# A change to a kernel

A Trainium2 kernel in Tile. Each change is traced through the code before it is run; then its result is given, and at the end why.

## The inputs

The reference program's inputs, by name, type and shape:

~~~text
r_token_idx: int32 [16384, 32]
r_mh1_idx: int32 [16384, 20]
r_mh2_idx: int32 [16384, 20]
r_mh3_idx: int32 [16384, 20]
r_oh1_idx: int32 [16384]
r_oh2_idx: int32 [16384]
r_oh3_idx: int32 [16384]
r_oh4_idx: int32 [16384]
L0_rec_word_emb: float32 [50000, 300]
L0_rec_emb_mh1: float32 [1000, 64]
L0_rec_emb_mh2: float32 [5000, 64]
L0_rec_emb_mh3: float32 [10000, 64]
L0_rec_emb_oh1: float32 [100, 64]
L0_rec_emb_oh2: float32 [50, 64]
L0_rec_emb_oh3: float32 [20, 64]
L0_rec_emb_oh4: float32 [1000, 64]
L0_rec_wide_mh1: float32 [1000, 1]
L0_rec_wide_mh2: float32 [5000, 1]
L0_rec_wide_mh3: float32 [10000, 1]
L0_rec_wide_oh1: float32 [100, 1]
L0_rec_wide_oh2: float32 [50, 1]
L0_rec_wide_oh3: float32 [20, 1]
L0_rec_wide_oh4: float32 [1000, 1]
L0_rec_W1: float32 [748, 1024]
L0_rec_b1: float32 [1024]
L0_rec_W2: float32 [1024, 512]
L0_rec_b2: float32 [512]
L0_rec_W3: float32 [512, 256]
L0_rec_b3: float32 [256]
L0_rec_Wd: float32 [256, 1]
L0_rec_bd: float32 [1]
~~~

## The kernel

This version passes the check below.

~~~python
from contextlib import ExitStack
import concourse.bass as bass
import concourse.tile as tile
from concourse import mybir
from concourse.masks import make_identity
from concourse._compat import with_exitstack
F32 = mybir.dt.float32
F16 = mybir.dt.float16
BF16 = mybir.dt.bfloat16
I32 = mybir.dt.int32
U32 = mybir.dt.uint32
AF = mybir.ActivationFunctionType
ALU = mybir.AluOpType
AX = mybir.AxisListType
P = 128
N_TOK, TOK_D = 32, 300
N_MH, EMB = 20, 64
ROW = EMB + 1
D1, D2, D3 = 1024, 512, 256
PAIR = 2
BLOCK = PAIR * P
ROWS_S = N_MH + 1
GS = 6
GROUPS = 22
GP = GS * ROWS_S
TAIL = P - (GROUPS - 1) * GS
V = {1: 1000, 2: 5000, 3: 10000}
PARTNER = {1: ("oh3", 20), 2: ("oh1", 100), 3: ("oh2", 50)}
NL = {t: -(-(V[t] + PARTNER[t][1]) // P) for t in V}
BATCHES = {3: [2] * 11, 2: [4] * 5 + [2], 1: [8, 8, 6]}
PER_BANK = {3: 1, 2: 2, 1: 8}
G_O4 = TOK_D
G_W = TOK_D + EMB
G_E = G_W + 4
G_COLS = G_E + 6 * EMB
SLOT = {"e1": 0, "e2": 1, "e3": 2, "o1": 3, "o2": 4, "o3": 5}
PLACES = {3: ("e3", "o2"), 2: ("e2", "o1"), 1: ("e1", "o3")}
TOK_GROUP = 4
IDX_TILES = 2
TOKIDX_TILES = 8
def merge(main, side):
    tm = sum(w for w, _ in main) or 1.0
    ts = sum(w for w, _ in side) or 1.0
    i = j = 0
    am = as_ = 0.0
    while i < len(main) or j < len(side):
        if j >= len(side) or (i < len(main) and am / tm <= as_ / ts):
            am += main[i][0]
            main[i][1]()
            i += 1
        else:
            as_ += side[j][0]
            side[j][1]()
            j += 1
@with_exitstack
def kernel_body(
    ctx: ExitStack,
    tc: tile.TileContext,
    idx_tok: bass.AP,
    idx_mh: bass.AP,
    cst: bass.AP,
    off: bass.AP,
    word: bass.AP,
    oh4: bass.AP,
    tab1: bass.AP,
    tab2: bass.AP,
    tab3: bass.AP,
    tabo: bass.AP,
    w1: bass.AP,
    b1: bass.AP,
    w2: bass.AP,
    b2: bass.AP,
    w3: bass.AP,
    b3: bass.AP,
    wd: bass.AP,
    bd: bass.AP,
    out: bass.AP,
):
    nc = tc.nc
    NT = out.shape[0] // P
    issued = {}
    def keep(ins):
        prev = issued.get(ins.ins.engine)
        if prev is not None:
            tc.add_manual_dep(
                ins.ins,
                prev.name,
                mybir.DependencyInfo(mybir.DependencyClass.NoSync, mybir.DependencyReason.DATA),
                reason="issue order",
            )
        issued[ins.ins.engine] = ins.ins
        return ins
    M1, M2 = D1 // P, D2 // P
    const = ctx.enter_context(tc.tile_pool(name="const", bufs=1))
    idxp = ctx.enter_context(tc.tile_pool(name="idx", bufs=2))
    tmpp = ctx.enter_context(tc.tile_pool(name="tmp", bufs=1))
    tokp = ctx.enter_context(tc.tile_pool(name="tok", bufs=5))
    gp = ctx.enter_context(tc.tile_pool(name="g", bufs=4))
    hotp = ctx.enter_context(tc.tile_pool(name="hot", bufs=3))
    cntp = ctx.enter_context(tc.tile_pool(name="cnt", bufs=1))
    ps_c = ctx.enter_context(tc.tile_pool(name="ps_c", bufs=3, space=bass.MemoryType.PSUM))
    ps_s = ctx.enter_context(tc.tile_pool(name="ps_s", bufs=2, space=bass.MemoryType.PSUM))
    ps_t = ctx.enter_context(tc.tile_pool(name="ps_t", bufs=1, space=bass.MemoryType.PSUM))
    ps_h = ctx.enter_context(tc.tile_pool(name="ps_h", bufs=2, space=bass.MemoryType.PSUM))
    chunk_rows = [
        [(0, 128)],
        [(128, 256)],
        [(256, 300), (684, 748)],
        [(300, 428)],
        [(428, 556)],
        [(556, 684)],
    ]
    chunk_k = [sum(b - a for a, b in rows) for rows in chunk_rows]
    NK = len(chunk_rows)
    tok_tiles = {}
    def tok_index(i):
        q = i // TOKIDX_TILES
        if q not in tok_tiles:
            n = min(TOKIDX_TILES, NT - q * TOKIDX_TILES)
            it = idxp.tile([P, TOKIDX_TILES, N_TOK + 1], I32, name="it")
            nc.sync.dma_start(
                out=it[:, :n, :], in_=idx_tok[:, q * TOKIDX_TILES : q * TOKIDX_TILES + n, :]
            )
            tok_tiles[q] = it
        return tok_tiles[q][:, i % TOKIDX_TILES, :].bitcast(U32)
    tok_index(0)
    cst_sb = const.tile([P, 5], F32, name="cst_sb")
    nc.sync.dma_start(out=cst_sb, in_=cst)
    off_sb = const.tile([P, IDX_TILES * 3 * GROUPS], I32, name="off_sb")
    nc.sync.dma_start(out=off_sb, in_=off)
    n_iota = NL[3] * GS
    iota_i = tmpp.tile([P, n_iota], I32, name="iota_i")
    nc.gpsimd.iota(iota_i, pattern=[[1, n_iota]], base=0, channel_multiplier=0)
    iota = const.tile([P, n_iota], F16, name="iota")
    keep(nc.vector.tensor_copy(iota, iota_i))
    ident = const.tile([P, P], F32, name="ident")
    make_identity(nc, ident)
    mh_tiles = {}
    def mh_index(i):
        q = i // IDX_TILES
        if q not in mh_tiles:
            shape = [GP, IDX_TILES, 3, GROUPS]
            raw = tmpp.tile(shape, I32, name="raw")
            nc.sync.dma_start(out=raw, in_=idx_mh[:, q * IDX_TILES : (q + 1) * IDX_TILES])
            v = tmpp.tile(shape, I32, name="v")
            n = IDX_TILES * 3 * GROUPS
            keep(nc.vector.tensor_tensor(
                v.rearrange("p a b c -> p (a b c)"),
                raw.rearrange("p a b c -> p (a b c)"),
                off_sb[:GP],
                ALU.add,
            ))
            hl = tmpp.tile([GP, 2, n], I32, name="hl")
            vf = v.rearrange("p a b c -> p (a b c)")
            keep(nc.vector.tensor_scalar(hl[:, 0, :], vf, P - 1, None, ALU.bitwise_and))
            keep(nc.vector.tensor_scalar(hl[:, 1, :], vf, 7, None, ALU.logical_shift_right))
            hl16 = idxp.tile([GP, 2, n, 2], F16, name="hl16")
            keep(nc.vector.tensor_copy(hl16[:, 0], hl[:, 0, :].unsqueeze(2).to_broadcast([GP, n, 2])))
            keep(nc.vector.tensor_scalar(
                hl16[:, 1],
                hl[:, 1, :].unsqueeze(2).to_broadcast([GP, n, 2]),
                float(GS),
                cst_sb[:GP, 0:1],
                ALU.mult,
                ALU.add,
            ))
            mh_tiles[q] = hl16.rearrange("p k (a b c) e -> p k a b c e", a=IDX_TILES, b=3)
        return mh_tiles[q][:, :, i % IDX_TILES]
    mh_index(0)
    tabs, tabo_sb = {}, const.tile([P, 3, 3, EMB], BF16, name="tabo_sb")
    for t in (3, 2, 1):
        tabs[t] = const.tile([P, NL[t], 3 * ROW], BF16, name=f"tab{t}_sb")
    def split(dst3, src):
        keep(nc.scalar.activation(dst3(0), src, AF.Copy))
        keep(nc.vector.tensor_tensor(src, src, dst3(0), ALU.subtract))
        keep(nc.scalar.activation(dst3(1), src, AF.Copy))
        keep(nc.vector.tensor_tensor(dst3(2), src, dst3(1), ALU.subtract))
    CH = 10
    with tc.tile_pool(name="stage", bufs=4) as stp:
        for t, src in ((3, tab3), (2, tab2), (1, tab1)):
            for c in range(0, NL[t], CH):
                n = min(CH, NL[t] - c)
                st = stp.tile([P, CH, ROW], F32, name="st")
                nc.sync.dma_start(
                    out=st[:, :n, :],
                    in_=src[:, c * ROW : (c + n) * ROW].rearrange("p (c d) -> p c d", d=ROW),
                )
                tb = tabs[t][:, c : c + n, :]
                emb = tb[:, :, 0 : 3 * EMB].rearrange("p c (l d) -> p c l d", d=EMB)
                split(lambda l: emb[:, :, l, :], st[:, :n, 0:EMB])
                split(lambda l: tb[:, :, 3 * EMB + l : 3 * EMB + l + 1], st[:, :n, EMB:ROW])
        st = stp.tile([P, CH, ROW], F32, name="st")
        so = st[:, 0:3, 0:EMB]
        nc.sync.dma_start(out=so, in_=tabo.rearrange("p (t d) -> p t d", d=EMB))
        split(lambda l: tabo_sb[:, :, l, :], so)
    w1_sb = const.tile([P, NK, D1], F32, name="w1_sb")
    for k, rows in enumerate(chunk_rows):
        at = 0
        for a, b in rows:
            nc.sync.dma_start(out=w1_sb[at : at + b - a, k, :], in_=w1[a:b, :])
            at += b - a
    w2_sb = const.tile([P, M1, D2], F32, name="w2_sb")
    nc.sync.dma_start(out=w2_sb, in_=w2.rearrange("(k p) m -> p k m", p=P))
    w3_sb = const.tile([P, M2, D3], F32, name="w3_sb")
    nc.sync.dma_start(out=w3_sb, in_=w3.rearrange("(k p) m -> p k m", p=P))
    wd_sb = const.tile([P, D3], F32, name="wd_sb")
    nc.sync.dma_start(out=wd_sb, in_=wd.to_broadcast([P, D3]))
    b3_sb = const.tile([P, D3], F32, name="b3_sb")
    nc.sync.dma_start(out=b3_sb, in_=b3.to_broadcast([P, D3]))
    b1_sb = const.tile([P, M1], F32, name="b1_sb")
    nc.sync.dma_start(out=b1_sb, in_=b1)
    b2_sb = const.tile([P, M2], F32, name="b2_sb")
    nc.sync.dma_start(out=b2_sb, in_=b2)
    bd_sb = const.tile([P, 1], F32, name="bd_sb")
    nc.sync.dma_start(out=bd_sb, in_=bd.to_broadcast([P, 1]))
    logits = const.tile([P, NT], F32, name="logits")
    hp = ctx.enter_context(tc.tile_pool(name="h", bufs=1))
    gs = {}
    def gather(dst, table, index):
        keep(nc.gpsimd.indirect_dma_start(
            out=dst,
            out_offset=None,
            in_=table,
            in_offset=bass.IndirectOffsetOnAxis(ap=index, axis=0),
        ))
    def token_steps(i):
        g = gp.tile([P, G_COLS], F32, name="g")
        gs[i] = g
        it = tok_index(i)
        state = {}
        def group(q):
            def run():
                rows = tokp.tile([P, TOK_GROUP * TOK_D], F32, name="tok_rows")
                for t in range(TOK_GROUP):
                    j = q * TOK_GROUP + t
                    gather(rows[:, t * TOK_D : (t + 1) * TOK_D], word, it[:, j : j + 1])
                if q == 0:
                    state["acc"] = rows
                    return
                if q == N_TOK // TOK_GROUP - 1:
                    gather(g[:, G_O4 : G_O4 + ROW], oh4, it[:, N_TOK : N_TOK + 1])
                acc = state["acc"]
                keep(nc.vector.tensor_add(acc, acc, rows))
                if q == N_TOK // TOK_GROUP - 1:
                    h = TOK_GROUP * TOK_D // 2
                    keep(nc.vector.tensor_add(acc[:, 0:h], acc[:, 0:h], acc[:, h : 2 * h]))
                    keep(nc.vector.tensor_add(g[:, 0:TOK_D], acc[:, 0:TOK_D], acc[:, TOK_D : 2 * TOK_D]))
            return run
        return [group(q) for q in range(N_TOK // TOK_GROUP)]
    batches = []
    for i in range(NT):
        for t in (3, 2, 1):
            at = 0
            for n in BATCHES[t]:
                batches.append((i, t, at, n))
                at += n
    built = {}
    LEAD = 2
    build_next = [0]
    def build(k):
        i, t, at, n = batches[k]
        ix = mh_index(i)[:, :, t - 1, at : at + n, :]
        hot = hotp.tile([P, 8 * P], BF16, name="hot_h")
        keep(nc.vector.tensor_tensor(
            hot[:GP, : n * P].rearrange("p (g a e) -> p g a e", g=n, e=2),
            iota[:GP, 0:P]
            .rearrange("p (a e) -> p a e", e=2)
            .unsqueeze(1)
            .to_broadcast([GP, n, P // 2, 2]),
            ix[:, 0].unsqueeze(2).to_broadcast([GP, n, P // 2, 2]),
            ALU.is_equal,
        ))
        w = NL[t] * GS
        low = hotp.tile([P, 2 * NL[3] * GS + 12], BF16, name="hot_l")
        keep(nc.vector.tensor_tensor(
            low[:GP, : n * w].rearrange("p (g a e) -> p g a e", g=n, e=2),
            iota[:GP, 0:w]
            .rearrange("p (a e) -> p a e", e=2)
            .unsqueeze(1)
            .to_broadcast([GP, n, w // 2, 2]),
            ix[:, 1].unsqueeze(2).to_broadcast([GP, n, w // 2, 2]),
            ALU.is_equal,
        ))
        built[k] = (hot, low)
    counts = {}
    def count_steps(i, t):
        base = i * sum(len(b) for b in BATCHES.values())
        base += {3: 0, 2: len(BATCHES[3]), 1: len(BATCHES[3]) + len(BATCHES[2])}[t]
        w = NL[t] * GS
        cnt = cntp.tile([P, NL[t], P], BF16, name=f"cnt{t}")
        counts[t] = cnt
        steps = []
        for b, n in enumerate(BATCHES[t]):
            k = base + b
            for c in range(0, n, PER_BANK[t]):
                m = min(PER_BANK[t], n - c)
                def run(k=k, c=c, m=m, first=(c == 0)):
                    if first:
                        while build_next[0] <= min(k + LEAD, len(batches) - 1):
                            build(build_next[0])
                            build_next[0] += 1
                    at = batches[k][2]
                    hot, low = built[k]
                    ps = ps_c.tile([P, 512], F32, name="pc")
                    full = 0
                    for x in range(m):
                        lhs = hot[:, (c + x) * P : (c + x + 1) * P]
                        rhs = low[:, (c + x) * w : (c + x + 1) * w]
                        if at + c + x < GROUPS - 1:
                            keep(nc.tensor.matmul(
                                ps[:, x * w : (x + 1) * w], lhs[:GP], rhs[:GP], start=True, stop=True
                            ))
                            full += 1
                        else:
                            kk = TAIL * ROWS_S
                            keep(nc.tensor.matmul(
                                ps[:, x * w : x * w + NL[t] * TAIL],
                                lhs[:kk],
                                rhs[:kk].rearrange("p (l s) -> p l s", s=GS)[:, :, 0:TAIL],
                                start=True,
                                stop=True,
                            ))
                    s0 = (at + c) * GS
                    if full:
                        keep(nc.scalar.activation(
                            cnt[:, :, s0 : s0 + full * GS].rearrange(
                                "p l (x s) -> p x l s", s=GS
                            ),
                            ps[:, 0 : full * w].rearrange("p (x l s) -> p x l s", x=full, s=GS),
                            AF.Copy,
                        ))
                    if full < m:
                        keep(nc.scalar.activation(
                            cnt[:, :, s0 + full * GS : P],
                            ps[:, full * w : full * w + NL[t] * TAIL].rearrange(
                                "p (l s) -> p l s", s=TAIL
                            ),
                            AF.Copy,
                        ))
                steps.append((m * max(w / 2.4, 28.0), run))
        return steps
    def table_steps(i, t):
        steps = []
        state = {}
        cnt = counts[t]
        def mm(lo):
            def run():
                if lo == 0:
                    state["acc"] = ps_s.tile([P, 512], F32, name="acc")
                keep(nc.tensor.matmul(
                    state["acc"][:, 0 : 3 * ROW],
                    cnt[:, lo, :],
                    tabs[t][:, lo, :],
                    start=(lo == 0),
                    stop=(lo == NL[t] - 1),
                ))
            return run
        def finish():
            acc = state["acc"]
            g = gs[i]
            keep(nc.tensor.matmul(
                acc[:, 3 * ROW : 3 * ROW + 3 * EMB],
                cnt[:, NL[t] - 1, :],
                tabo_sb[:, t - 1].rearrange("p l d -> p (l d)"),
                start=True,
                stop=True,
            ))
            a, b = (SLOT[x] for x in PLACES[t])
            blocks = g[:, G_E:G_COLS].rearrange("p (x d) -> p x d", d=EMB)
            keep(nc.vector.tensor_reduce(
                blocks[:, a : b + 1 : b - a, :],
                acc[:, 0 : 6 * ROW]
                .rearrange("p (x e) -> p x e", x=2)[:, :, 0 : 3 * EMB]
                .rearrange("p x (l d) -> p x d l", d=EMB),
                AX.X,
                ALU.add,
            ))
            keep(nc.vector.tensor_reduce(
                g[:, G_W + t : G_W + t + 1], acc[:, 3 * EMB : 3 * ROW], AX.X, ALU.add
            ))
        for lo in range(NL[t]):
            steps.append((82.0, mm(lo)))
        steps.append((82.0, finish))
        return steps
    def chunk(g, k):
        if k < 2:
            return g[:, k * P : (k + 1) * P]
        if k == 2:
            return g[:, 2 * P : TOK_D + EMB]
        return g[:, G_E + (k - 3) * P : G_E + (k - 2) * P]
    def mlp_steps(j):
        tiles = [gs.pop(j * PAIR + s) for s in range(PAIR)]
        steps = []
        st = {}
        def trans(ks):
            def run():
                if "x" not in st:
                    st["x"] = hp.tile([P, NK, BLOCK], F32, name="x")
                x = st["x"]
                pt = ps_t.tile([P, 512], F32, name="pt")
                for c, k in enumerate(ks):
                    for s, g in enumerate(tiles):
                        at = c * BLOCK + s * P
                        if k == 0:
                            col = j * PAIR + s
                            keep(
                                nc.vector.tensor_reduce(
                                    logits[:, col : col + 1], g[:, G_W : G_W + 4], AX.X, ALU.add
                                )
                            )
                        keep(nc.tensor.transpose(pt[: chunk_k[k], at : at + P], chunk(g, k), ident))
                if ks == (0, 1):
                    keep(nc.scalar.activation(
                        x[:, 0:2, :],
                        pt.rearrange("p (k b) -> p k b", k=2),
                        AF.Copy,
                        scale=1.0 / N_TOK,
                    ))
                    return
                for c, k in enumerate(ks):
                    scale = {
                        2: cst_sb[: chunk_k[2], 1:2],
                        3: 1.0 / N_MH,
                        4: cst_sb[:, 2:3],
                        5: 1.0,
                    }[k]
                    keep(nc.scalar.activation(
                        x[: chunk_k[k], k, :],
                        pt[: chunk_k[k], c * BLOCK : (c + 1) * BLOCK],
                        AF.Copy,
                        scale=scale,
                    ))
            return run
        for ks in ((0, 1), (2, 3), (4, 5)):
            steps.append((4 * 110.0, trans(ks)))
        def layer(src, dst, weights, bias, kks, n_out):
            for m in range(n_out):
                for k, kk in enumerate(kks):
                    def run(m=m, k=k, kk=kk):
                        if dst not in st:
                            st[dst] = hp.tile([P, n_out, BLOCK], F32, name=dst)
                        if k == 0:
                            st["ph"] = ps_h.tile([P, BLOCK], F32, name="ph")
                        keep(nc.tensor.matmul(
                            st["ph"],
                            weights[:kk, k, m * P : (m + 1) * P],
                            st[src][:kk, k, :],
                            start=(k == 0),
                            stop=(k == len(kks) - 1),
                        ))
                        if k == len(kks) - 1:
                            keep(nc.scalar.activation(
                                st[dst][:, m, :], st["ph"], AF.Relu, bias=bias[:, m : m + 1]
                            ))
                    steps.append((440.0, run))
        layer("x", "h1", w1_sb, b1_sb, chunk_k, M1)
        layer("h1", "h2", w2_sb, b2_sb, [P] * M1, M2)
        for s in range(PAIR):
            for k in range(M2):
                def run(s=s, k=k):
                    if k == 0:
                        st["ph"] = ps_h.tile([P, D3], F32, name="ph")
                    keep(nc.tensor.matmul(
                        st["ph"],
                        st["h2"][:, k, s * P : (s + 1) * P],
                        w3_sb[:, k, :],
                        start=(k == 0),
                        stop=(k == M2 - 1),
                    ))
                    if k == M2 - 1:
                        h3 = hp.tile([P, D3], F32, name="h3")
                        keep(nc.vector.tensor_add(h3, st["ph"], b3_sb))
                        t3 = hp.tile([P, D3], F32, name="t3")
                        dot = hp.tile([P, 1], F32, name="dot")
                        keep(nc.vector.scalar_tensor_tensor(
                            t3, h3, 0.0, wd_sb, ALU.max, ALU.mult
                        ))
                        keep(nc.vector.tensor_reduce(dot, t3, AX.X, ALU.add))
                        c = j * PAIR + s
                        keep(nc.vector.tensor_add(logits[:, c : c + 1], logits[:, c : c + 1], dot))
                steps.append((440.0, run))
        return steps
    def cut(steps, n):
        total = sum(w for w, _ in steps)
        parts, acc = [[] for _ in range(n)], 0.0
        for w, f in steps:
            parts[min(int(acc / total * n), n - 1)].append((w, f))
            acc += w
        return parts
    backlog = []
    def phase(main, side, tok):
        mlp = backlog.pop(0) if backlog else []
        seq = []
        merge(
            [(w, lambda w=w, f=f: seq.append((w, f))) for w, f in main],
            [(w, lambda w=w, f=f: seq.append((w, f))) for w, f in side],
        )
        seq2 = []
        merge(
            [(w, lambda w=w, f=f: seq2.append((w, f))) for w, f in seq],
            [(w, lambda w=w, f=f: seq2.append((w, f))) for w, f in mlp],
        )
        merge(seq2, [(1.0, f) for f in tok])
    for i in range(NT + 1):
        side = []
        if i > 0:
            side = table_steps(i - 1, 2) + table_steps(i - 1, 1)
        if i < NT:
            tok = token_steps(i)
            phase(count_steps(i, 3), side, tok[:4])
        else:
            phase([], side, [])
        if i > 0 and i % PAIR == 0:
            backlog.extend(cut(mlp_steps(i // PAIR - 1), 2 * PAIR))
        if i < NT:
            main = count_steps(i, 2) + count_steps(i, 1)
            phase(main, table_steps(i, 3), tok[4:])
    while backlog:
        phase([], [], [])
    po = ps_t.tile([P, 512], F32, name="pt")
    keep(nc.tensor.transpose(po[:NT, 0:P], logits, ident))
    y = hp.tile([NT, P], F32, name="y")
    keep(nc.scalar.activation(y, po[:NT, 0:P], AF.Sigmoid, bias=bd_sb[:NT, :]))
    nc.sync.dma_start(out=out.rearrange("(t p) o -> t (p o)", p=P), in_=y)
def kernel(**inputs):
    import numpy as np
    import concourse.bacc as bacc
    from concourse.bass_utils import run_bass_kernel_spmd
    a = {k: np.asarray(v) for k, v in inputs.items()}
    def w(name):
        return a["L0_rec_" + name]
    batch = a["r_token_idx"].shape[0]
    nt = batch // P
    laid = {}
    tok = np.concatenate([a["r_token_idx"], a["r_oh4_idx"][:, None]], axis=1)
    laid["idx_tok"] = tok.reshape(nt, P, N_TOK + 1).transpose(1, 0, 2)
    groups = []
    for t in (1, 2, 3):
        x = np.concatenate([a[f"r_mh{t}_idx"], a[f"r_{PARTNER[t][0]}_idx"][:, None]], axis=1)
        x = x.reshape(nt, P, ROWS_S)
        x = np.concatenate([x, np.zeros((nt, GROUPS * GS - P, ROWS_S), x.dtype)], axis=1)
        groups.append(x.reshape(nt, GROUPS, GP))
    laid["idx_mh"] = np.stack(groups, axis=1).transpose(3, 0, 1, 2)
    p = np.arange(P)
    cst = np.zeros((P, 5), np.float32)
    cst[:, 0] = p // ROWS_S
    cst[:, 1] = np.where(p < TOK_D - 2 * P, 1.0 / N_TOK, 1.0)
    cst[:, 2] = np.where(p < EMB, 1.0 / N_MH, 1.0)
    laid["cst"] = cst
    off = np.stack([np.where(p % ROWS_S == N_MH, V[t], 0) for t in (1, 2, 3)], axis=1)
    off = np.broadcast_to(off[:, None, :, None], (P, IDX_TILES, 3, GROUPS))
    laid["off"] = off.reshape(P, -1).astype(np.int32)
    laid["word_emb"] = w("word_emb")
    laid["oh4"] = np.concatenate([w("emb_oh4"), w("wide_oh4")], axis=1)
    ohs = []
    for t in (1, 2, 3):
        name, n = PARTNER[t]
        x = np.zeros((NL[t] * P, ROW), np.float32)
        x[: V[t], :EMB] = w(f"emb_mh{t}")
        x[: V[t], EMB:] = w(f"wide_mh{t}")
        x[V[t] : V[t] + n, EMB:] = w(f"wide_{name}")
        laid[f"tab{t}"] = x.reshape(NL[t], P, ROW).transpose(1, 0, 2).reshape(P, NL[t] * ROW)
        o = np.zeros((P, EMB), np.float32)
        at = V[t] % P
        o[at : at + n] = w(f"emb_{name}")
        ohs.append(o)
    laid["tabo"] = np.concatenate(ohs, axis=1)
    laid["W1"], laid["b1"] = w("W1"), w("b1").reshape(-1, P).T
    laid["W2"], laid["b2"] = w("W2"), w("b2").reshape(-1, P).T
    laid["W3"], laid["b3"] = w("W3"), w("b3").reshape(1, -1)
    laid["Wd"] = w("Wd").reshape(1, -1)
    laid["bd"] = w("bd").reshape(1, 1)
    nc = bacc.Bacc("TRN2", target_bir_lowering=False, num_devices=1)
    arrays, args = {}, []
    for name, x in laid.items():
        x = np.ascontiguousarray(x)
        arrays[f"in_{name}_dram"] = x
        args.append(
            nc.dram_tensor(
                f"in_{name}_dram", x.shape, mybir.dt.from_np(x.dtype), kind="ExternalInput"
            ).ap()
        )
    args.append(nc.dram_tensor("out_0_dram", (batch, 1), F32, kind="ExternalOutput").ap())
    with tile.TileContext(nc) as tc:
        kernel_body(tc, *args)
    r = run_bass_kernel_spmd(nc, [arrays], core_ids=[0])
    return r.results[0]["out_0_dram"]
~~~

## The check

Each version is built for the chip and then run in the instruction-level simulator with its race detector on. The run must end, and the outputs must be finite and agree with the reference within bounds. A version can fail by a data race, a semaphore race, a deadlock, NaN or inf, wrong values, a read of memory that it has not written, or a refusal by the build. The simulator fills memory that was never written with NaN and refuses most reads of bytes that still belong to an earlier tile. Tile gives a tile its slot at its first write; tiles of one tag take their slots in the order in which the code first writes them, while other ready work may be reordered; a deadlock over slots is found when the kernel is built.

## Change 1, to the kernel above

~~~diff
--- before.py
+++ after.py
@@ -27,17 +27,24 @@
 V = {1: 1000, 2: 5000, 3: 10000}
 PARTNER = {1: ("oh3", 20), 2: ("oh1", 100), 3: ("oh2", 50)}
 NL = {t: -(-(V[t] + PARTNER[t][1]) // P) for t in V}
-BATCHES = {3: [2] * 11, 2: [4] * 5 + [2], 1: [8, 8, 6]}
-PER_BANK = {3: 1, 2: 2, 1: 8}
+BATCHES = {3: [2] * 11, 2: [4] * 5 + [2], 1: [6, 6, 6, 4]}
+PER_BANK = {3: 1, 2: 2, 1: 6}
 G_O4 = TOK_D
-G_W = TOK_D + EMB
-G_E = G_W + 4
-G_COLS = G_E + 6 * EMB
+G_E = G_O4 + ROW
+G_COLS = G_E + 6 * ROW
 SLOT = {"e1": 0, "e2": 1, "e3": 2, "o1": 3, "o2": 4, "o3": 5}
+WIDE_IN_FRONT = ("mh1", "mh3", "oh2")
 PLACES = {3: ("e3", "o2"), 2: ("e2", "o1"), 1: ("e1", "o3")}
 TOK_GROUP = 4
+SP_EVERY, SP_FIRST = 9, 9
+SP_GROUP = 4
+LEAD = 3
+BURST = 2
+DELAY = 0.25
 IDX_TILES = 2
-TOKIDX_TILES = 8
+TOKIDX_TILES = 4
+def special_tiles(nt):
+    return list(range(SP_FIRST, nt, SP_EVERY))
 def merge(main, side):
     tm = sum(w for w, _ in main) or 1.0
     ts = sum(w for w, _ in side) or 1.0
@@ -58,10 +65,13 @@
     tc: tile.TileContext,
     idx_tok: bass.AP,
     idx_mh: bass.AP,
+    idx_sp: bass.AP,
     cst: bass.AP,
     off: bass.AP,
     word: bass.AP,
     oh4: bass.AP,
+    mh3: bass.AP,
+    oh2: bass.AP,
     tab1: bass.AP,
     tab2: bass.AP,
     tab3: bass.AP,
@@ -96,12 +106,13 @@
     tmpp = ctx.enter_context(tc.tile_pool(name="tmp", bufs=1))
     tokp = ctx.enter_context(tc.tile_pool(name="tok", bufs=5))
     gp = ctx.enter_context(tc.tile_pool(name="g", bufs=4))
-    hotp = ctx.enter_context(tc.tile_pool(name="hot", bufs=3))
+    hotp = ctx.enter_context(tc.tile_pool(name="hot", bufs=LEAD + 1))
+    hp = ctx.enter_context(tc.tile_pool(name="h", bufs=1))
+    spp = ctx.enter_context(tc.tile_pool(name="sp", bufs=2))
     cntp = ctx.enter_context(tc.tile_pool(name="cnt", bufs=1))
     ps_c = ctx.enter_context(tc.tile_pool(name="ps_c", bufs=3, space=bass.MemoryType.PSUM))
     ps_s = ctx.enter_context(tc.tile_pool(name="ps_s", bufs=2, space=bass.MemoryType.PSUM))
-    ps_t = ctx.enter_context(tc.tile_pool(name="ps_t", bufs=1, space=bass.MemoryType.PSUM))
-    ps_h = ctx.enter_context(tc.tile_pool(name="ps_h", bufs=2, space=bass.MemoryType.PSUM))
+    ps_h = ctx.enter_context(tc.tile_pool(name="ps_h", bufs=3, space=bass.MemoryType.PSUM))
     chunk_rows = [
         [(0, 128)],
         [(128, 256)],
@@ -123,13 +134,16 @@
             )
             tok_tiles[q] = it
         return tok_tiles[q][:, i % TOKIDX_TILES, :].bitcast(U32)
+    special = special_tiles(NT)
     tok_index(0)
+    isp_i = const.tile([P, max(len(special), 1), N_MH + 1], I32, name="isp_i")
+    isp_sb = isp_i.bitcast(U32)
     cst_sb = const.tile([P, 5], F32, name="cst_sb")
     nc.sync.dma_start(out=cst_sb, in_=cst)
     off_sb = const.tile([P, IDX_TILES * 3 * GROUPS], I32, name="off_sb")
     nc.sync.dma_start(out=off_sb, in_=off)
     n_iota = NL[3] * GS
-    iota_i = tmpp.tile([P, n_iota], I32, name="iota_i")
+    iota_i = gp.tile([P, G_COLS], F32, name="g").bitcast(I32)[:, :n_iota]
     nc.gpsimd.iota(iota_i, pattern=[[1, n_iota]], base=0, channel_multiplier=0)
     iota = const.tile([P, n_iota], F16, name="iota")
     keep(nc.vector.tensor_copy(iota, iota_i))
@@ -139,26 +153,21 @@
     def mh_index(i):
         q = i // IDX_TILES
         if q not in mh_tiles:
-            shape = [GP, IDX_TILES, 3, GROUPS]
-            raw = tmpp.tile(shape, I32, name="raw")
-            nc.sync.dma_start(out=raw, in_=idx_mh[:, q * IDX_TILES : (q + 1) * IDX_TILES])
-            v = tmpp.tile(shape, I32, name="v")
             n = IDX_TILES * 3 * GROUPS
-            keep(nc.vector.tensor_tensor(
-                v.rearrange("p a b c -> p (a b c)"),
-                raw.rearrange("p a b c -> p (a b c)"),
-                off_sb[:GP],
-                ALU.add,
-            ))
-            hl = tmpp.tile([GP, 2, n], I32, name="hl")
-            vf = v.rearrange("p a b c -> p (a b c)")
-            keep(nc.vector.tensor_scalar(hl[:, 0, :], vf, P - 1, None, ALU.bitwise_and))
-            keep(nc.vector.tensor_scalar(hl[:, 1, :], vf, 7, None, ALU.logical_shift_right))
+            v = tmpp.tile([GP, n], I32, name="v")
+            nc.sync.dma_start(
+                out=v.rearrange("p (a b c) -> p a b c", a=IDX_TILES, b=3),
+                in_=idx_mh[:, q * IDX_TILES : (q + 1) * IDX_TILES],
+            )
+            keep(nc.vector.tensor_tensor(v, v, off_sb[:GP], ALU.add))
+            hi = tmpp.tile([GP, n], I32, name="hi")
+            keep(nc.vector.tensor_scalar(hi, v, P - 1, None, ALU.bitwise_and))
+            keep(nc.vector.tensor_scalar(v, v, 7, None, ALU.logical_shift_right))
             hl16 = idxp.tile([GP, 2, n, 2], F16, name="hl16")
-            keep(nc.vector.tensor_copy(hl16[:, 0], hl[:, 0, :].unsqueeze(2).to_broadcast([GP, n, 2])))
+            keep(nc.vector.tensor_copy(hl16[:, 0], hi.unsqueeze(2).to_broadcast([GP, n, 2])))
             keep(nc.vector.tensor_scalar(
                 hl16[:, 1],
-                hl[:, 1, :].unsqueeze(2).to_broadcast([GP, n, 2]),
+                v.unsqueeze(2).to_broadcast([GP, n, 2]),
                 float(GS),
                 cst_sb[:GP, 0:1],
                 ALU.mult,
@@ -167,54 +176,74 @@
             mh_tiles[q] = hl16.rearrange("p k (a b c) e -> p k a b c e", a=IDX_TILES, b=3)
         return mh_tiles[q][:, :, i % IDX_TILES]
     mh_index(0)
-    tabs, tabo_sb = {}, const.tile([P, 3, 3, EMB], BF16, name="tabo_sb")
+    tabs, tabo_sb = {}, const.tile([P, 3, 3, ROW], BF16, name="tabo_sb")
     for t in (3, 2, 1):
         tabs[t] = const.tile([P, NL[t], 3 * ROW], BF16, name=f"tab{t}_sb")
-    def split(dst3, src):
-        keep(nc.scalar.activation(dst3(0), src, AF.Copy))
-        keep(nc.vector.tensor_tensor(src, src, dst3(0), ALU.subtract))
-        keep(nc.scalar.activation(dst3(1), src, AF.Copy))
-        keep(nc.vector.tensor_tensor(dst3(2), src, dst3(1), ALU.subtract))
-    CH = 10
-    with tc.tile_pool(name="stage", bufs=4) as stp:
-        for t, src in ((3, tab3), (2, tab2), (1, tab1)):
-            for c in range(0, NL[t], CH):
-                n = min(CH, NL[t] - c)
-                st = stp.tile([P, CH, ROW], F32, name="st")
-                nc.sync.dma_start(
-                    out=st[:, :n, :],
-                    in_=src[:, c * ROW : (c + n) * ROW].rearrange("p (c d) -> p c d", d=ROW),
-                )
-                tb = tabs[t][:, c : c + n, :]
-                emb = tb[:, :, 0 : 3 * EMB].rearrange("p c (l d) -> p c l d", d=EMB)
-                split(lambda l: emb[:, :, l, :], st[:, :n, 0:EMB])
-                split(lambda l: tb[:, :, 3 * EMB + l : 3 * EMB + l + 1], st[:, :n, EMB:ROW])
-        st = stp.tile([P, CH, ROW], F32, name="st")
-        so = st[:, 0:3, 0:EMB]
-        nc.sync.dma_start(out=so, in_=tabo.rearrange("p (t d) -> p t d", d=EMB))
-        split(lambda l: tabo_sb[:, :, l, :], so)
+    def split_steps():
+        stages = [("h1", M1), ("x", NK), ("h2", M2)]
+        runs = []
+        for t, src in ((3, tab3), (2, tab2), (1, tab1), (0, tabo)):
+            c, end = 0, NL[t] if t else 3
+            while c < end:
+                n = min(stages[len(runs) % 3][1] * BLOCK // ROW, end - c)
+                parts = (tabs[t] if t else tabo_sb.rearrange("p t l d -> p t (l d)"))[:, c : c + n, :]
+                runs.append((parts.rearrange("p c (l d) -> p c l d", d=ROW), src, c, n))
+                c += n
+        staged = {}
+        def load(k):
+            if k >= len(runs):
+                return
+            _, src, c, n = runs[k]
+            name, cols = stages[k % 3]
+            st = hp.tile([P, cols, BLOCK], F32, name=name).rearrange("p a b -> p (a b)")
+            nc.sync.dma_start(out=st[:, : n * ROW], in_=src[:, c * ROW : (c + n) * ROW])
+            staged[k] = st[:, : n * ROW].rearrange("p (c d) -> p c d", d=ROW)
+        def step(k):
+            def run():
+                if k < len(runs):
+                    keep(nc.scalar.activation(runs[k][0][:, :, 0, :], staged[k], AF.Copy))
+                if k > 0:
+                    prev = runs[k - 1][0]
+                    keep(nc.scalar.activation(prev[:, :, 1, :], staged[k - 1], AF.Copy))
+                if k < len(runs):
+                    keep(
+                        nc.vector.tensor_tensor(
+                            staged[k], staged[k], runs[k][0][:, :, 0, :], ALU.subtract
+                        )
+                    )
+                if k > 0:
+                    keep(
+                        nc.vector.tensor_tensor(
+                            prev[:, :, 2, :], staged[k - 1], prev[:, :, 1, :], ALU.subtract
+                        )
+                    )
+                    load(k + 2)
+            return run
+        for k in range(3):
+            load(k)
+        return [(1.0, step(k)) for k in range(len(runs) + 1)]
     w1_sb = const.tile([P, NK, D1], F32, name="w1_sb")
-    for k, rows in enumerate(chunk_rows):
-        at = 0
-        for a, b in rows:
-            nc.sync.dma_start(out=w1_sb[at : at + b - a, k, :], in_=w1[a:b, :])
-            at += b - a
     w2_sb = const.tile([P, M1, D2], F32, name="w2_sb")
-    nc.sync.dma_start(out=w2_sb, in_=w2.rearrange("(k p) m -> p k m", p=P))
     w3_sb = const.tile([P, M2, D3], F32, name="w3_sb")
-    nc.sync.dma_start(out=w3_sb, in_=w3.rearrange("(k p) m -> p k m", p=P))
     wd_sb = const.tile([P, D3], F32, name="wd_sb")
-    nc.sync.dma_start(out=wd_sb, in_=wd.to_broadcast([P, D3]))
     b3_sb = const.tile([P, D3], F32, name="b3_sb")
-    nc.sync.dma_start(out=b3_sb, in_=b3.to_broadcast([P, D3]))
     b1_sb = const.tile([P, M1], F32, name="b1_sb")
-    nc.sync.dma_start(out=b1_sb, in_=b1)
     b2_sb = const.tile([P, M2], F32, name="b2_sb")
-    nc.sync.dma_start(out=b2_sb, in_=b2)
     bd_sb = const.tile([P, 1], F32, name="bd_sb")
-    nc.sync.dma_start(out=bd_sb, in_=bd.to_broadcast([P, 1]))
+    def load_weights():
+        for k, rows in enumerate(chunk_rows):
+            at = 0
+            for a, b in rows:
+                keep(nc.scalar.dma_start(out=w1_sb[at : at + b - a, k, :], in_=w1[a:b, :]))
+                at += b - a
+        keep(nc.scalar.dma_start(out=w2_sb, in_=w2.rearrange("(k p) m -> p k m", p=P)))
+        keep(nc.scalar.dma_start(out=w3_sb, in_=w3.rearrange("(k p) m -> p k m", p=P)))
+        keep(nc.scalar.dma_start(out=wd_sb, in_=wd.to_broadcast([P, D3])))
+        keep(nc.scalar.dma_start(out=b3_sb, in_=b3.to_broadcast([P, D3])))
+        keep(nc.scalar.dma_start(out=b1_sb, in_=b1))
+        keep(nc.scalar.dma_start(out=b2_sb, in_=b2))
+        keep(nc.scalar.dma_start(out=bd_sb, in_=bd.to_broadcast([P, 1])))
     logits = const.tile([P, NT], F32, name="logits")
-    hp = ctx.enter_context(tc.tile_pool(name="h", bufs=1))
     gs = {}
     def gather(dst, table, index):
         keep(nc.gpsimd.indirect_dma_start(
@@ -224,8 +253,7 @@
             in_offset=bass.IndirectOffsetOnAxis(ap=index, axis=0),
         ))
     def token_steps(i):
-        g = gp.tile([P, G_COLS], F32, name="g")
-        gs[i] = g
+        g = gs[i]
         it = tok_index(i)
         state = {}
         def group(q):
@@ -247,20 +275,45 @@
                     keep(nc.vector.tensor_add(g[:, 0:TOK_D], acc[:, 0:TOK_D], acc[:, TOK_D : 2 * TOK_D]))
             return run
         return [group(q) for q in range(N_TOK // TOK_GROUP)]
-    batches = []
+    def special_steps(n, i):
+        state = {}
+        def block(name):
+            at = G_E + SLOT[name] * ROW
+            return gs[i][:, at : at + ROW]
+        def group(q):
+            def run():
+                rows = spp.tile([P, SP_GROUP * ROW], F32, name="sp_rows")
+                for t in range(SP_GROUP):
+                    j = q * SP_GROUP + t
+                    gather(rows[:, t * ROW : (t + 1) * ROW], mh3, isp_sb[:, n, j : j + 1])
+                if q == 0:
+                    state["acc"] = rows
+                    return
+                acc = state["acc"]
+                keep(nc.vector.tensor_add(acc, acc, rows))
+                if q == N_MH // SP_GROUP - 1:
+                    gather(block("o2"), oh2, isp_sb[:, n, N_MH : N_MH + 1])
+                    h = 2 * ROW
+                    keep(nc.vector.tensor_add(acc[:, 0:h], acc[:, 0:h], acc[:, h : 2 * h]))
+                    keep(nc.vector.tensor_add(block("e3"), acc[:, 0:ROW], acc[:, ROW:h]))
+            return run
+        return [group(q) for q in range(N_MH // SP_GROUP)]
+    batches, base_of = [], {}
     for i in range(NT):
         for t in (3, 2, 1):
+            if t == 3 and i in special:
+                continue
+            base_of[i, t] = len(batches)
             at = 0
             for n in BATCHES[t]:
                 batches.append((i, t, at, n))
                 at += n
     built = {}
-    LEAD = 2
     build_next = [0]
     def build(k):
         i, t, at, n = batches[k]
         ix = mh_index(i)[:, :, t - 1, at : at + n, :]
-        hot = hotp.tile([P, 8 * P], BF16, name="hot_h")
+        hot = hotp.tile([P, 6 * P], BF16, name="hot_h")
         keep(nc.vector.tensor_tensor(
             hot[:GP, : n * P].rearrange("p (g a e) -> p g a e", g=n, e=2),
             iota[:GP, 0:P]
@@ -284,8 +337,7 @@
         built[k] = (hot, low)
     counts = {}
     def count_steps(i, t):
-        base = i * sum(len(b) for b in BATCHES.values())
-        base += {3: 0, 2: len(BATCHES[3]), 1: len(BATCHES[3]) + len(BATCHES[2])}[t]
+        base = base_of[i, t]
         w = NL[t] * GS
         cnt = cntp.tile([P, NL[t], P], BF16, name=f"cnt{t}")
         counts[t] = cnt
@@ -359,25 +411,22 @@
             acc = state["acc"]
             g = gs[i]
             keep(nc.tensor.matmul(
-                acc[:, 3 * ROW : 3 * ROW + 3 * EMB],
+                acc[:, 3 * ROW : 6 * ROW],
                 cnt[:, NL[t] - 1, :],
                 tabo_sb[:, t - 1].rearrange("p l d -> p (l d)"),
                 start=True,
                 stop=True,
             ))
             a, b = (SLOT[x] for x in PLACES[t])
-            blocks = g[:, G_E:G_COLS].rearrange("p (x d) -> p x d", d=EMB)
-            keep(nc.vector.tensor_reduce(
-                blocks[:, a : b + 1 : b - a, :],
-                acc[:, 0 : 6 * ROW]
-                .rearrange("p (x e) -> p x e", x=2)[:, :, 0 : 3 * EMB]
-                .rearrange("p x (l d) -> p x d l", d=EMB),
-                AX.X,
-                ALU.add,
-            ))
-            keep(nc.vector.tensor_reduce(
-                g[:, G_W + t : G_W + t + 1], acc[:, 3 * EMB : 3 * ROW], AX.X, ALU.add
-            ))
+            blocks = g[:, G_E:G_COLS].rearrange("p (x d) -> p x d", d=ROW)
+            keep(
+                nc.vector.tensor_reduce(
+                    blocks[:, a : b + 1 : b - a, :],
+                    acc[:, 0 : 6 * ROW].rearrange("p (x l d) -> p x d l", x=2, l=3),
+                    AX.X,
+                    ALU.add,
+                )
+            )
         for lo in range(NL[t]):
             steps.append((82.0, mm(lo)))
         steps.append((82.0, finish))
@@ -387,7 +436,8 @@
             return g[:, k * P : (k + 1) * P]
         if k == 2:
             return g[:, 2 * P : TOK_D + EMB]
-        return g[:, G_E + (k - 3) * P : G_E + (k - 2) * P]
+        at = G_E + (k - 3) * 2 * ROW + 1
+        return g[:, at : at + 2 * EMB]
     def mlp_steps(j):
         tiles = [gs.pop(j * PAIR + s) for s in range(PAIR)]
         steps = []
@@ -397,17 +447,25 @@
                 if "x" not in st:
                     st["x"] = hp.tile([P, NK, BLOCK], F32, name="x")
                 x = st["x"]
-                pt = ps_t.tile([P, 512], F32, name="pt")
+                pt = ps_h.tile([P, 512], F32, name="ph")
                 for c, k in enumerate(ks):
                     for s, g in enumerate(tiles):
                         at = c * BLOCK + s * P
                         if k == 0:
                             col = j * PAIR + s
+                            col = logits[:, j * PAIR + s : j * PAIR + s + 1]
+                            at = G_E - 1
                             keep(
                                 nc.vector.tensor_reduce(
-                                    logits[:, col : col + 1], g[:, G_W : G_W + 4], AX.X, ALU.add
+                                    col,
+                                    g[:, at : at + 6 * ROW].rearrange(
+                                        "p (c d) -> p c d", d=2 * ROW
+                                    )[:, :, 0:2],
+                                    AX.XY,
+                                    ALU.add,
                                 )
                             )
+                            keep(nc.vector.tensor_add(col, col, g[:, G_COLS - 1 : G_COLS]))
                         keep(nc.tensor.transpose(pt[: chunk_k[k], at : at + P], chunk(g, k), ident))
                 if ks == (0, 1):
                     keep(nc.scalar.activation(
@@ -440,7 +498,7 @@
                         if dst not in st:
                             st[dst] = hp.tile([P, n_out, BLOCK], F32, name=dst)
                         if k == 0:
-                            st["ph"] = ps_h.tile([P, BLOCK], F32, name="ph")
+                            st["ph"] = ps_h.tile([P, 512], F32, name="ph")[:, 0:BLOCK]
                         keep(nc.tensor.matmul(
                             st["ph"],
                             weights[:kk, k, m * P : (m + 1) * P],
@@ -459,7 +517,7 @@
             for k in range(M2):
                 def run(s=s, k=k):
                     if k == 0:
-                        st["ph"] = ps_h.tile([P, D3], F32, name="ph")
+                        st["ph"] = ps_h.tile([P, 512], F32, name="ph")[:, 0:D3]
                     keep(nc.tensor.matmul(
                         st["ph"],
                         st["h2"][:, k, s * P : (s + 1) * P],
@@ -470,26 +528,34 @@
                     if k == M2 - 1:
                         h3 = hp.tile([P, D3], F32, name="h3")
                         keep(nc.vector.tensor_add(h3, st["ph"], b3_sb))
-                        t3 = hp.tile([P, D3], F32, name="t3")
                         dot = hp.tile([P, 1], F32, name="dot")
                         keep(nc.vector.scalar_tensor_tensor(
-                            t3, h3, 0.0, wd_sb, ALU.max, ALU.mult
+                            h3, h3, 0.0, wd_sb, ALU.max, ALU.mult
                         ))
-                        keep(nc.vector.tensor_reduce(dot, t3, AX.X, ALU.add))
+                        keep(nc.vector.tensor_reduce(dot, h3, AX.X, ALU.add))
                         c = j * PAIR + s
                         keep(nc.vector.tensor_add(logits[:, c : c + 1], logits[:, c : c + 1], dot))
                 steps.append((440.0, run))
         return steps
-    def cut(steps, n):
-        total = sum(w for w, _ in steps)
-        parts, acc = [[] for _ in range(n)], 0.0
+    def bursts(steps):
+        out = []
         for w, f in steps:
-            parts[min(int(acc / total * n), n - 1)].append((w, f))
-            acc += w
-        return parts
-    backlog = []
+            if out and out[-1][0] == w and len(out[-1][1]) < BURST:
+                out[-1][1].append(f)
+            else:
+                out.append((w, [f]))
+        def run(fs):
+            return lambda: [f() for f in fs]
+        return [(w * len(fs), run(fs)) for w, fs in out]
+    total = (len(chunk_k) * M1 + M1 * M2 + M2 * PAIR) * 440.0 + 12 * 110.0
+    stream, quota = [], [0.0]
     def phase(main, side, tok):
-        mlp = backlog.pop(0) if backlog else []
+        mlp, n = [], 0.0
+        while stream and n < quota[0]:
+            w, f = stream.pop(0)
+            mlp.append((w, f))
+            n += w
+        quota[0] += total / (2 * PAIR) - n
         seq = []
         merge(
             [(w, lambda w=w, f=f: seq.append((w, f))) for w, f in main],
@@ -501,25 +567,47 @@
             [(w, lambda w=w, f=f: seq2.append((w, f))) for w, f in mlp],
         )
         merge(seq2, [(1.0, f) for f in tok])
+    extra = [[] for _ in range(2 * NT + 1)]
+    for n, i in enumerate(special):
+        steps = special_steps(n, i)
+        for q, f in enumerate(steps):
+            extra[2 * i + 1 - (len(steps) - 1 - q) * 2 * SP_EVERY // len(steps)].append(f)
+    tok, ramp = [], [4, 3, 3, 3, 3]
+    def take():
+        n = ramp.pop(0) if ramp else N_TOK // TOK_GROUP // 2
+        head = tok[:n]
+        del tok[:n]
+        return head
     for i in range(NT + 1):
-        side = []
+        main, side = [], []
         if i > 0:
             side = table_steps(i - 1, 2) + table_steps(i - 1, 1)
         if i < NT:
-            tok = token_steps(i)
-            phase(count_steps(i, 3), side, tok[:4])
-        else:
-            phase([], side, [])
+            if i not in special:
+                main = count_steps(i, 3)
+            gs[i] = gp.tile([P, G_COLS], F32, name="g")
+        if i == 0:
+            side = split_steps()
+            nc.sync.dma_start(out=isp_i, in_=idx_sp)
+        if i < NT:
+            tok += token_steps(i)
+        phase(main, side, take() + extra[2 * i])
+        if i == 1:
+            load_weights()
         if i > 0 and i % PAIR == 0:
-            backlog.extend(cut(mlp_steps(i // PAIR - 1), 2 * PAIR))
+            if i == PAIR:
+                quota[0] = total / (2 * PAIR)
+                stream.append((DELAY * total / (2 * PAIR), lambda: None))
+            stream.extend(bursts(mlp_steps(i // PAIR - 1)))
         if i < NT:
             main = count_steps(i, 2) + count_steps(i, 1)
-            phase(main, table_steps(i, 3), tok[4:])
-    while backlog:
+            side = [] if i in special else table_steps(i, 3)
+            phase(main, side, take() + extra[2 * i + 1])
+    while stream:
         phase([], [], [])
-    po = ps_t.tile([P, 512], F32, name="pt")
+    po = ps_h.tile([P, 512], F32, name="ph")
     keep(nc.tensor.transpose(po[:NT, 0:P], logits, ident))
-    y = hp.tile([NT, P], F32, name="y")
+    y = hp.tile([P, D3], F32, name="h3")[:NT, 0:P]
     keep(nc.scalar.activation(y, po[:NT, 0:P], AF.Sigmoid, bias=bd_sb[:NT, :]))
     nc.sync.dma_start(out=out.rearrange("(t p) o -> t (p o)", p=P), in_=y)
 def kernel(**inputs):
@@ -541,6 +629,9 @@
         x = np.concatenate([x, np.zeros((nt, GROUPS * GS - P, ROWS_S), x.dtype)], axis=1)
         groups.append(x.reshape(nt, GROUPS, GP))
     laid["idx_mh"] = np.stack(groups, axis=1).transpose(3, 0, 1, 2)
+    sp = np.concatenate([a["r_mh3_idx"], a["r_oh2_idx"][:, None]], axis=1)
+    sp = sp.reshape(nt, P, N_MH + 1)[special_tiles(nt) or [0]]
+    laid["idx_sp"] = sp.transpose(1, 0, 2)
     p = np.arange(P)
     cst = np.zeros((P, 5), np.float32)
     cst[:, 0] = p // ROWS_S
@@ -551,18 +642,20 @@
     off = np.broadcast_to(off[:, None, :, None], (P, IDX_TILES, 3, GROUPS))
     laid["off"] = off.reshape(P, -1).astype(np.int32)
     laid["word_emb"] = w("word_emb")
-    laid["oh4"] = np.concatenate([w("emb_oh4"), w("wide_oh4")], axis=1)
+    def rows(name):
+        x = [w("emb_" + name), w("wide_" + name)]
+        return np.concatenate(x[::-1] if name in WIDE_IN_FRONT else x, axis=1)
+    laid["oh4"] = rows("oh4")
+    laid["mh3"] = rows("mh3")
+    laid["oh2"] = rows("oh2")
     ohs = []
     for t in (1, 2, 3):
+        x = np.zeros((NL[t] * P, ROW), np.float32)
+        x[: V[t]] = rows(f"mh{t}")
+        laid[f"tab{t}"] = x.reshape(NL[t], P, ROW).transpose(1, 0, 2).reshape(P, NL[t] * ROW)
         name, n = PARTNER[t]
-        x = np.zeros((NL[t] * P, ROW), np.float32)
-        x[: V[t], :EMB] = w(f"emb_mh{t}")
-        x[: V[t], EMB:] = w(f"wide_mh{t}")
-        x[V[t] : V[t] + n, EMB:] = w(f"wide_{name}")
-        laid[f"tab{t}"] = x.reshape(NL[t], P, ROW).transpose(1, 0, 2).reshape(P, NL[t] * ROW)
-        o = np.zeros((P, EMB), np.float32)
-        at = V[t] % P
-        o[at : at + n] = w(f"emb_{name}")
+        o = np.zeros((P, ROW), np.float32)
+        o[V[t] % P : V[t] % P + n] = rows(name)
         ohs.append(o)
     laid["tabo"] = np.concatenate(ohs, axis=1)
     laid["W1"], laid["b1"] = w("W1"), w("b1").reshape(-1, P).T
~~~

### Trace

1. Diff in order.
 - Constants: `BATCHES[1]` [6,6,6,4], `PER_BANK[1]` 6; `G_COLS` 755; `WIDE_IN_FRONT`; `LEAD` 3; `TOKIDX_TILES` 4.
 - Pools: `hot` bufs 4, `hp` earlier, new `sp` (2), `ps_t` gone, `ps_h` 3.
 - New `isp_i`; `iota_i` moves into tag "g"; `mh_index` works in place on `v`.
 - Table split staged in tags "h1", "x", "h2"; weights loaded from the ACT queue.
 - `special_steps` gathers mh3/oh2 for tiles 9, 18, ...; `base_of` replaces the base sum.
 - `finish` writes 65-wide blocks; `chunk` and the logits reduce change columns.
 - One `ph` tag; `h3` in place and reused for `y`; `stream`/`quota` replaces `backlog`; `take` delays token steps.
 - Host layout: `idx_sp`, `mh3`, `oh2`, 65-wide `tabo`.

2. PSUM: 3 + 2 + 3 = 8 banks, exactly the eight present. All `ph` tiles are [P,512] F32, one bank each. `pc` for t=1 holds 6·48 = 288 columns, t=2 holds 480, t=3 holds 474. They fit.

3. SBUF per partition, rounded up to 32 B, taking NT = 32. Const: tables 30816+15616+3120, tabo 1184, w1 24576, w2 16384, w3 4096, wd and b3 2048, cst/off/iota/ident 2032, biases 96, logits 128, isp 256: 100352. idx 704+2112 = 2816. tmp 1088. tok 24000. g 4·3040 = 12160. hot 4·(1536+1920) = 13824. h 6144+8192+4096+1024+32 = 19488. sp 2112. cnt 32512. Sum 208352 against about 212992 usable. The same sum for the old version is about 209 KB, so the new one is no larger. Even NT = 128 adds only about 1.3 KB.

4. Do the operands fit their tiles? `hot_h` is 6·P and the largest n is 6. `hot_l` holds 960; t=2 needs 4·240 = 960, t=3 948, t=1 288. The last t=1 batch starts at 18 with 4 groups: three full, and group 21 takes the tail path. The total is 22.

5. Hot slots: at batch k, `build_next` runs to k+3, so k..k+3 are live in 4 slots. Building k+3 needs the slot of k-1, whose matmuls were all issued by earlier steps. No kept PE instruction that it waits for comes later.

6. `mh_index`: `hi` is taken from `v` before `v` is shifted in place, and `hl16[:, 1]` reads the shifted `v`. That gives the same values as before. `hl16` has two slots and the lookahead of 3 batches reaches only one group further.

7. Columns. Slots are 65 wide from `G_E` = 365. Chunk 3 starts at G_E+1: e1 has its wide column in front, so 64 of e1 and then 64 of e2. Chunk 4 starts at G_E+131: e3 (wide in front), then o1. Chunk 5 starts at G_E+261: o2 (wide in front), then o3. `WIDE_IN_FRONT` lists mh1, mh3, oh2, which matches.
 Wide sum: the pairs at G_E-1+130c are (oh4, e1), (e2, e3), (o1, o2), and `G_COLS - 1` adds o3. All seven are counted once. The slice ends at 754 < 755.

8. `finish`: the second matmul writes columns 195..389. Its start clears the written bits of the bank, but the Trainium skill on PSUM says bits are cleared, not data, and the first group has already ended. The reduce view `p x d l` has strides 195, 1, 65 inside 390. Output slices are 2:5:2, 1:4:2, 0:6:5, two blocks each. Only one input is from PSUM.

9. Does `tabo` still lie in the last chunk? Offsets: 10000%128 = 16 (+50), 5000%128 = 8 (+100), 1000%128 = 104 (+20 = 124). All lie within 128. The partner's wide value is now in `tabo`, and `tab` rows there are zero, so no double count.

10. Split staging: capacities 31, 23, 15 rows for h1, x, h2. Runs: 31, 23, 15, 10 | 23, 15, 2 | 8 | 3, nine runs and ten steps. Step 0: high part of run 0, then subtract. Step 1: high of run 1, middle of run 0 from the reduced stage, subtract run 1, low of run 0, then `load(3)` into h1, whose last reader was just issued. The step of index 9 finishes run 8 and `load` returns. Every part is written before `table_steps(0, 3)` is issued in the next phase. MLP use of these tags starts later.

11. Weights: `load_weights()` follows phase 2; the first use is in phase 5 or later. Every destination is written as before.

12. Token delay. Taken: 4, 3, 3, 3, 3 = 16 by the end of phase 4, exactly tiles 0 and 1, and `mlp_steps(0)` is built after phase 4. Then 4 per phase; tile i ends in phase 2(i+1). The final phase 2·NT takes the last four. A middle pair j is built after phase 4j+4, where tile 2j+1 ended. The g read therefore always follows its writers in code, which is what Tile tracks. Index tiles: q=2 is fetched at i=8, when tile 7 still reads q=1 and q=0 is finished, so two slots suffice.

13. Special tile 9: phases 19-14, 19-10, 19-7, 19-3, 19 = 5, 9, 12, 16, 19. `gs[9]` exists from phase 18. Next special 18 starts at phase 23, after 19. Slots in `sp`: `acc` holds one and the rows alternate through the other. Would a fixed rotation stall on `acc`? The token pool already needs a free slot behind a held `acc` with 8 tiles in 5 slots, so slots come from those released; each row tile is released by an add issued before the next gather. 20 rows: five groups of four, summed into `acc`, then halved twice (4·65 → 2·65 → 65). Column e3 and block o2 replace the skipped table step.

14. `g` slots: `iota_i` is the first tile of the tag and ends with the iota copy. Tile i is first written in phase 2i+1, special ones too, so first writes keep code order. Tile 2j+4 first writes in phase 4j+9; the transposes of pair j come near the start of phase 4j+5. Four slots are ample. All columns 0..754 are written: 300 tokens, 65 oh4, 6·65.

15. `base_of` and `batches` skip (special, 3) alike, and `table_steps(i, 3)` is skipped as well, so `counts[3]` is not read stale.

16. Stream: one MLP is 91·440 = 40040 = `total`; the quota is 10010 per phase. With the delay item the stream holds 42542 at phase 5 and four phases use about 40040 before the next pair is appended. The order of x, h1, h2 over `hp` bufs=1 stays sequential. The final `while stream` always gains quota, so it ends.

17. `h3` in place: each element is read and written at its own address. `y` takes `h3` after its readers. `col` is written by the reduce, then added in place by the same engine; Tile orders these. `isp_i` is loaded in phase 0, before phase 5 reads it.

18. Host arguments: idx_tok, idx_mh, idx_sp, cst, off, word_emb, oh4, mh3, oh2, tab1-3, tabo follow the signature. `idx_sp` is [P, n, 21], matching `isp_i`, also with no special tile.

19. Weighing. No fault was found. The riskiest access is the MLP's read of the delayed token columns and the gathered e3/o2 blocks; the ramp `[4, 3, 3, 3, 3]` and the special index ending at `2 * i + 1` close it. Remaining doubt: `bitcast` on an unwritten tile, `AX.XY`, and the tight SBUF. The forecast is a pass.

Verdict before the run: it passes the check (chance of passing: 87 in 100).

### Result

The version read memory that it had not written, or went out of bounds.

~~~text
RuntimeError: Attempt to read data for psum tensor ph_1368 (id: 108) accessed memory that's partially uninitialized
~~~

## Trying a fix

The message says that a read of the PSUM tile `ph_1368` covers bytes never written. In `trans`, `at = c * BLOCK + s * P` is the destination column of the transpose. For `k == 0` the change's line `at = G_E - 1` overwrites it with 364 before `pt[: chunk_k[k], at : at + P]` is evaluated. Both halves of chunk 0 therefore land in columns 364..491. Chunk 1 then writes 256..511, so columns 0..255 stay unwritten. The activation for `ks == (0, 1)` reads all 512 columns of `pt`, now tagged "ph". The repair has to keep the transpose's column apart from the logits column: a separate name in the logits view does so and leaves the sum unchanged. The other new `at`, in `chunk` and `block`, are local to their functions.

~~~diff
--- before.py
+++ after.py
@@ -455,9 +455,9 @@
                             col = j * PAIR + s
                             col = logits[:, j * PAIR + s : j * PAIR + s + 1]
-                            at = G_E - 1
+                            wide = G_E - 1
                             keep(
                                 nc.vector.tensor_reduce(
                                     col,
-                                    g[:, at : at + 6 * ROW].rearrange(
+                                    g[:, wide : wide + 6 * ROW].rearrange(
                                         "p (c d) -> p c d", d=2 * ROW
                                     )[:, :, 0:2],
~~~

With `wide` as a name of its own, chunk 0 goes to columns 0..127 and 128..255 and chunk 1 to 256..511, so the activation reads only written columns. The logits reduce still starts at 364. No tile, slot or instruction is added. The remaining risk is a fault that the early stop hid: the special tiles, the delayed token steps, or the final output through `h3`. Recounting these shows none, so a pass is likely. Chance of passing: 90 in 100.

The patched version passed the check.

The run confirms that the renamed `wide` ends the uninitialized read and that the rest of the change passes the check; the patched version was not run on a chip. The patch cures the fault and gives up no overlap and no part of the change. Writing `G_E - 1` directly in the slice would serve too. "The other new `at`, in `chunk` and `block`" is incomplete: `load_weights` also sets one, likewise local.

## Why change 1 failed

The rule comes from the code: Python rebinds a plain local, so an assignment inside `if k == 0:` holds for every later use until the name is bound again, here in the next iteration. Before the change this block assigned no `at`: it sliced `g[:, G_W : G_W + 4]`.

A chip would give wrong values (inferred, not run). The Trainium skill on PSUM says its contents persist, so chunk 0 of `x` would take stale data with no error.

The trace in hindsight. Step 7 stopped short: its column counts hold, but it missed the reuse of the name. It checked the range starting at `G_E-1`, found 754 < 755, and closed. It treated `at` as private to the reduce, though the kept `keep(nc.tensor.transpose(...))` below it still reads that name. Step 2 counted the `ph` banks, but no step ran the transposes of `ks == (0, 1)` by hand. Doing so gives starts 364, 364, 256, 384 against a reader of 0:512. Both the earlier assignment and the later use stand as context in the same hunk.

Step 19's "No fault was found" falls with it. Its forecast of a pass was wrong too, and neither the access that it called the riskiest nor the doubts that it listed were the cause: with those unchanged, the patched version passed.

Step 3 has small slips. The cst/off/iota/ident group is 2048 bytes, and `tab1_sb` pads from 3120 to 3136. The `it` tiles hold 4·33 int32 values, 528 bytes padded to 544, so the two slots take 1088 bytes and not 704. The total is therefore 208768, still under about 212,800. Steps 4, 10, 12 and 13 hold on recount.

To carry over. When a change assigns a local name, look in the same function for an earlier binding of that name and for every use up to its next binding. Then list the columns written against those the next reader takes.
